# A change to a kernel

A Trainium2 kernel in Tile. Each change is traced through the code before it is run; then its result is given, and at the end why.

## The reference

~~~python
import numpy as np
import jax
import jax.numpy as jnp
def _softmax(x, axis=-1):
    return jax.nn.softmax(x, axis=axis)
def _gelu(x):
    return jax.nn.gelu(x, approximate=True)
def _silu(x):
    return jax.nn.silu(x)
def _sigmoid(x):
    return jax.nn.sigmoid(x)
def _layernorm(x, axis=-1, eps=1e-05):
    m = jnp.mean(x, axis=axis, keepdims=True)
    v = jnp.var(x, axis=axis, keepdims=True)
    return (x - m) / jnp.sqrt(v + eps)
def _scatter_add(tgt, idx, src, axis=0):
    return tgt.at[idx].add(src)
def _segment_sum(src, seg, n):
    return jax.ops.segment_sum(src, seg, n)
kernel_name = 'mk_prb_d1_jaxref_r2_11a9bf'
def setup_inputs(seed: int=0):
    np.random.seed(seed)
    _w = jnp.asarray
    def _L0_attn_setup():
        import jax, jax.numpy as jnp
        import numpy as np
        B, S, E = (2, 1024, 512)
        H, W_SIZE = (16, 128)
        D = E // H
        key = jax.random.key(seed)
        ks = jax.random.split(key, 7)
        std = 1.0 / np.sqrt(E)
        return {'x': jax.random.normal(ks[0], (B, S, E), dtype=jnp.float32), 'Wq': jax.random.normal(ks[1], (E, E), dtype=jnp.float32) * std, 'bq': jax.random.normal(ks[2], (E,), dtype=jnp.float32) * std, 'Wk': jax.random.normal(ks[3], (E, E), dtype=jnp.float32) * std, 'bk': jax.random.normal(ks[4], (E,), dtype=jnp.float32) * std, 'Wv': jax.random.normal(ks[5], (E, E), dtype=jnp.float32) * std, 'bv': jax.random.normal(ks[6], (E,), dtype=jnp.float32) * std}
    _L0_attn_in = _L0_attn_setup()
    def _L0_ffn_setup():
        import math
        import jax, jax.numpy as jnp
        import numpy as np
        CAPACITY_FACTOR = 1.25
        key = jax.random.key(seed)
        ks = jax.random.split(key, 5)
        B, S, H, F, E = (4, 2048, 512, 512, 32)
        scale_in = 1.0 / math.sqrt(H)
        scale_mid = 1.0 / math.sqrt(F)
        return {'x': jax.random.normal(ks[0], (B, S, H), dtype=jnp.float32), 'w_router': jax.random.normal(ks[1], (H, E), dtype=jnp.float32) * scale_in, 'w_gate': jax.random.normal(ks[2], (E, H, F), dtype=jnp.float32) * scale_in, 'w_up': jax.random.normal(ks[3], (E, H, F), dtype=jnp.float32) * scale_in, 'w_down': jax.random.normal(ks[4], (E, F, H), dtype=jnp.float32) * scale_mid}
    _L0_ffn_in = _L0_ffn_setup()
    _d = {'L0_attn_x': _L0_attn_in['x'], 'L0_attn_Wq': _L0_attn_in['Wq'], 'L0_attn_bq': _L0_attn_in['bq'], 'L0_attn_Wk': _L0_attn_in['Wk'], 'L0_attn_bk': _L0_attn_in['bk'], 'L0_attn_Wv': _L0_attn_in['Wv'], 'L0_attn_bv': _L0_attn_in['bv'], 'L0_ffn_w_router': _L0_ffn_in['w_router'], 'L0_ffn_w_gate': _L0_ffn_in['w_gate'], 'L0_ffn_w_up': _L0_ffn_in['w_up'], 'L0_ffn_w_down': _L0_ffn_in['w_down']}
    _x0 = _d['L0_attn_x']
    _d['L0_attn_x'] = jax.random.normal(jax.random.fold_in(jax.random.key(seed), 1), (8, 1024, 512), dtype=_x0.dtype)
    del _x0
    return _d
def reference(L0_attn_x, L0_attn_Wq, L0_attn_bq, L0_attn_Wk, L0_attn_bk, L0_attn_Wv, L0_attn_bv, L0_ffn_w_router, L0_ffn_w_gate, L0_ffn_w_up, L0_ffn_w_down):
    def _L0_attn_ref(x, Wq, bq, Wk, bk, Wv, bv):
        import jax, jax.numpy as jnp
        import numpy as np
        B, S, E = (2, 1024, 512)
        H, W_SIZE = (16, 128)
        D = E // H
        b, s, e = x.shape
        scale = jnp.float32(D) ** (-0.5)
        q = (x @ Wq.T + bq).reshape(b, H, s, D)
        k = (x @ Wk.T + bk).reshape(b, H, s, D)
        v = (x @ Wv.T + bv).reshape(b, H, s, D)
        i = jnp.arange(s)[:, None]
        j = jnp.arange(s)[None, :]
        mask = (j >= i - W_SIZE) & (j < i + W_SIZE)
        qk = jnp.einsum('bhid,bhjd->bhij', q, k)
        scores = jnp.where(mask, qk, 0.0) * scale
        probs = jax.nn.softmax(scores, axis=-1)
        out = jnp.einsum('bhij,bhjd->bhid', probs, v)
        out = out.transpose(0, 2, 1, 3).reshape(b, s, e)
        return out
    def _L0_ffn_ref(x, w_router, w_gate, w_up, w_down):
        import math
        import jax, jax.numpy as jnp
        import numpy as np
        CAPACITY_FACTOR = 1.25
        B, S, H = x.shape
        E = w_gate.shape[0]
        T = B * S
        C = int(math.ceil(CAPACITY_FACTOR * T / E))
        xt = x.reshape(T, H)
        logits = xt @ w_router
        probs = jax.nn.softmax(logits, axis=-1)
        top1 = jnp.argmax(probs, axis=-1)
        gate = jnp.take_along_axis(probs, top1[:, None], axis=1)[:, 0]
        onehot = jax.nn.one_hot(top1, E, dtype=jnp.int32)
        pos = jnp.cumsum(onehot, axis=0)[jnp.arange(T), top1] - 1
        accepted = pos < C
        slot = jnp.where(accepted, top1 * C + pos, E * C)
        buf = jnp.zeros((E * C + 1, H), dtype=x.dtype).at[slot].set(xt)
        buf = buf[:E * C].reshape(E, C, H)
        g = jnp.einsum('ech,ehf->ecf', buf, w_gate)
        u = jnp.einsum('ech,ehf->ecf', buf, w_up)
        y = jnp.einsum('ecf,efh->ech', jax.nn.silu(g) * u, w_down)
        out_tok = y.reshape(E * C, H)[jnp.clip(slot, 0, E * C - 1)]
        out_tok = jnp.where(accepted[:, None], out_tok * gate[:, None], 0.0)
        return (xt + out_tok).reshape(B, S, H)
    x = L0_attn_x
    xn = _layernorm(x, axis=-1)
    x = x + _L0_attn_ref(xn, L0_attn_Wq, L0_attn_bq, L0_attn_Wk, L0_attn_bk, L0_attn_Wv, L0_attn_bv) + _L0_ffn_ref(xn, L0_ffn_w_router, L0_ffn_w_gate, L0_ffn_w_up, L0_ffn_w_down)
    return x
_drawn_inputs = setup_inputs
def setup_inputs(seed=0):
    import zlib
    import numpy as np
    out = dict(_drawn_inputs(seed))
    spreads = {}
    factors = {'L0_attn_Wq': 2.833, 'L0_attn_bq': 8.0, 'L0_attn_bk': 8.0, 'L0_attn_bv': 8.0}
    for name, (base, spread) in spreads.items():
        noise = np.random.default_rng([zlib.crc32(name.encode()), seed]).standard_normal(out[name].shape)
        drawn = base * np.exp(spread * noise) if base else spread * noise
        out[name] = jnp.asarray(drawn.astype(out[name].dtype))
    for name, factor in factors.items():
        out[name] = (out[name] * factor).astype(out[name].dtype)
    return out
~~~

## The kernel

This version passes the check below.

~~~python
from contextlib import ExitStack
import concourse.bass as bass
import concourse.tile as tile
from concourse import mybir
from concourse.masks import make_identity
from concourse._compat import with_exitstack
F32 = mybir.dt.float32
F32R = mybir.dt.float32r
I32 = mybir.dt.int32
AF = mybir.ActivationFunctionType
ALU = mybir.AluOpType
AX = mybir.AxisListType
PSUM = bass.MemoryType.PSUM
DRAM = bass.MemoryType.DRAM
P = 128
D = 32
LN_EPS = 1e-5
FAR = float(1 << 22)
@with_exitstack
def kernel_body(
    ctx: ExitStack,
    tc: tile.TileContext,
    x: bass.AP,
    wqkv: list,
    bqk: bass.AP,
    bv: bass.AP,
    w_router: bass.AP,
    w_gate: bass.AP,
    w_up: bass.AP,
    w_down: bass.AP,
    out: bass.AP,
    B: int,
):
    nc = tc.nc
    T, E = x.shape
    S = T // B
    NE = w_router.shape[1]
    FF = w_gate.shape[2]
    NT = S // P
    KC = E // P
    FC = FF // P
    NCK = E // D
    TPB = P // NCK
    U = 512
    NU = T // U
    PU = U // P
    HS = NT // 2
    C = -(-5 * T // (4 * NE))
    QN = -(-C // P)
    QROWS = [min(P, C - q * P) for q in range(QN)]
    ROWS = P * NE * QN
    scale = D ** -0.5
    const = ctx.enter_context(tc.tile_pool(name="const", bufs=1))
    dram = ctx.enter_context(tc.tile_pool(name="dram", bufs=1, space=DRAM))
    xn_d = dram.tile([T, E], F32, name="xn_d")
    tab_d = dram.tile([ROWS, 2], I32, name="tab_d")
    ident = const.tile([P, P], F32, name="ident")
    make_identity(nc, ident)
    ones = const.tile([P, P], F32, name="ones")
    nc.gpsimd.memset(ones, 1.0)
    eps = const.tile([P, 1], F32, name="eps")
    nc.gpsimd.memset(eps, LN_EPS)
    mask = const.tile([P, 3 * P], F32, name="mask")
    nc.gpsimd.memset(mask, 1.0)
    nc.gpsimd.affine_select(
        out=mask[:, 0:P], in_=mask[:, 0:P], pattern=[[1, P]], compare_op=ALU.is_ge,
        fill=0.0, base=0, channel_multiplier=-1,
    )
    nc.gpsimd.affine_select(
        out=mask[:, 2 * P :], in_=mask[:, 2 * P :], pattern=[[-1, P]], compare_op=ALU.is_gt,
        fill=0.0, base=0, channel_multiplier=1,
    )
    tri = mask[:, 0:P]
    eid = const.tile([P, NE], F32, name="eid")
    nc.gpsimd.iota(
        eid, pattern=[[1, NE]], base=-NE, channel_multiplier=0, allow_small_or_imprecise_dtypes=True
    )
    pair = const.tile([P, B * NT, 2], I32, name="pair")
    pair_f = pair.bitcast(F32)
    nc.gpsimd.iota(pair[:, :, 0], pattern=[[P, B * NT]], base=0, channel_multiplier=1)
    row_i = const.tile([P, B * NT], I32, name="row_i")
    count = const.tile([P, NE], F32, name="count")
    nc.gpsimd.memset(count, 0.0)
    far_keys = const.tile([P, HS, 2, 2], F32, name="far_keys")
    nc.gpsimd.memset(far_keys, float(S - 3 * P))
    nc.gpsimd.memset(far_keys[:, 0, :, 0], float(S - 2 * P))
    nc.gpsimd.memset(far_keys[:, HS - 1, :, 1], float(S - 2 * P))
    tab = const.tile([P, NE * QN, 2], I32, name="tab")
    nc.gpsimd.memset(tab, 0)
    nc.gpsimd.iota(tab[:, :, 0], pattern=[[1, NE * QN]], base=T, channel_multiplier=NE * QN)
    tab_rows = tab_d.rearrange("(p r) c -> p r c", p=P)
    def load_raw(pool, w, name):
        t = pool.tile([P, KC, E], F32, tag="raw", name=f"raw_{name}")
        nc.sync.dma_start(out=t, in_=w.rearrange("(k p) f -> p k f", p=P))
        return t
    def split(pool, tag, name, raw):
        hi = pool.tile([P, KC, E], F32R, tag=f"{tag}h", name=f"{name}_h")
        lo = pool.tile([P, KC, E], F32R, tag=f"{tag}l", name=f"{name}_l")
        for h in range(2):
            ks = slice(h * KC // 2, (h + 1) * KC // 2)
            nc.scalar.copy(hi[:, ks], raw[:, ks])
            nc.vector.tensor_sub(lo[:, ks], raw[:, ks], hi[:, ks].bitcast(F32))
        return hi, lo
    with ExitStack() as ph:
        wp = ph.enter_context(tc.tile_pool(name="wqkv", bufs=1))
        xp = ph.enter_context(tc.tile_pool(name="xp", bufs=2))
        xtp = ph.enter_context(tc.tile_pool(name="xtp", bufs=1))
        stg = ph.enter_context(tc.tile_pool(name="stg", bufs=2))
        stk = ph.enter_context(tc.tile_pool(name="stk", bufs=2))
        vp = ph.enter_context(tc.tile_pool(name="vp", bufs=2))
        prob = ph.enter_context(tc.tile_pool(name="prob", bufs=2))
        ptp = ph.enter_context(tc.tile_pool(name="ptp", bufs=1))
        rout = ph.enter_context(tc.tile_pool(name="rout", bufs=1))
        small = ph.enter_context(tc.tile_pool(name="small", bufs=3))
        ps_s = ph.enter_context(tc.tile_pool(name="ps_s", bufs=3, space=PSUM))
        ps_t = ph.enter_context(tc.tile_pool(name="ps_t", bufs=2, space=PSUM))
        ps_o = ph.enter_context(tc.tile_pool(name="ps_o", bufs=1, space=PSUM))
        ps_m = ph.enter_context(tc.tile_pool(name="ps_m", bufs=2, space=PSUM))
        waiting = []
        turn = [0]
        def later(fn, turns):
            waiting.append((turn[0] + turns, fn))
        def tick():
            turn[0] += 1
            for item in [w for w in waiting if w[0] <= turn[0]]:
                waiting.remove(item)
                item[1]()
        mv_of = {}
        def load_x(b, t, name):
            xt = xp.tile([P, E], F32, tag="x", name=f"{name}_{b}_{t}")
            nc.sync.dma_start(out=xt, in_=x[b * S + t * P : b * S + (t + 1) * P, :])
            return xt
        def stats(b, tiles):
            if b not in mv_of:
                mv_of[b] = small.tile([P, NT, 2], F32, tag="mv", name=f"mv_{b}", bufs=2)
            xt = load_x(b, tiles[0], "xs")
            for t in tiles:
                nxt = load_x(b, t + 1, "xs") if t < tiles[-1] else None
                yield
                st = small.tile([P, 6], F32, tag="st", name=f"st_{b}_{t}")
                nc.vector.bn_stats(st, xt)
                nc.vector.bn_aggr(mv_of[b][:, t, :], st)
                xt = nxt
            ts = slice(tiles[0], tiles[-1] + 1)
            yield
            nc.scalar.activation(mv_of[b][:, ts, 1], mv_of[b][:, ts, 1], AF.Sqrt, bias=eps)
            yield
            nc.vector.reciprocal(mv_of[b][:, ts, 1], mv_of[b][:, ts, 1])
        def norm(b, tiles):
            mv = mv_of[b]
            xt = load_x(b, tiles[0], "xl")
            store = None
            for t in tiles:
                if store:
                    store()
                nxt = load_x(b, t + 1, "xl") if t < tiles[-1] else None
                yield
                xn = xp.tile([P, E], F32, tag="xn", name=f"xn_{b}_{t}")
                nc.vector.tensor_scalar(
                    xn, xt, mv[:, t, 0:1], mv[:, t, 1:2], ALU.subtract, ALU.mult
                )
                nc.gpsimd.tensor_add(xt, xt, xn)
                rows = slice(b * S + t * P, b * S + (t + 1) * P)
                def store(rows=rows, xn=xn, xt=xt):
                    nc.sync.dma_start(out=xn_d[rows, :], in_=xn)
                    nc.sync.dma_start(out=out[rows, :], in_=xt)
                xt = nxt
            yield
            store()
            normed[0] += len(tiles)
        normed = [0]
        def layer_norm(b, tiles):
            yield from stats(b, tiles)
            yield from norm(b, tiles)
        TR, MM = 109, 216
        def all_norms():
            for b in range(1, B):
                yield from layer_norm(b, range(NT))
        norms = all_norms()
        w_sb = []
        routes = []
        lg_of = {}
        qk_of, v_of = {}, {}
        xh = xtp.tile([P, KC, U], F32R, name="xh")
        xl = xtp.tile([P, KC, U], F32R, name="xl")
        xn_of = {}
        def load_xn(u, t):
            if u < NU:
                xn = xp.tile([P, E], F32, tag="xr", name=f"xr_{u}_{t}")
                nc.sync.dma_start(out=xn, in_=xn_d[u * U + t * P : u * U + (t + 1) * P, :])
                xn_of[u, t] = xn
        def transposes(u, t):
            if u < NU:
                xn = xn_of.pop((u, t))
                pt = ps_m.tile([P, KC, P], F32, tag="m", name=f"ptx_{u}_{t}")
                for k in range(KC):
                    nc.tensor.transpose(pt[:, k, :], xn[:, k * P : (k + 1) * P], ident)
                ts = slice(t * P, (t + 1) * P)
                nc.vector.tensor_copy(xh[:, :, ts], pt)
                nc.vector.tensor_sub(xl[:, :, ts], pt, xh[:, :, ts].bitcast(F32))
        def need(u):
            while normed[0] < (u + 1) * U // P and u < NU:
                next(norms, None)
        def project(u):
            b, n0 = u * U // S, u * U % S // P
            if u == 0:
                for t in range(PU):
                    load_xn(0, t)
                    yield 0
                    transposes(0, t)
                    yield 3 * MM
            if b not in lg_of:
                lg_of[b] = rout.tile([P, NT, NE], F32, tag="lg", name=f"lg_{b}", bufs=2)
            pl = ps_m.tile([2 * NE, U], F32, tag="m", name=f"pl_{u}")
            for k in range(KC):
                for j, r in enumerate((xh, xl)):
                    nc.tensor.matmul(
                        pl, wr_sb[:, k, :], r[:, k, :],
                        start=(k == 0 and j == 0), stop=(k == KC - 1 and j == 1),
                    )
                if k % 2:
                    yield 4 * MM
            lt = stg.tile([2 * NE, U], F32, tag="vs", name=f"lt_{u}", bufs=1)
            nc.scalar.copy(lt, pl)
            qk_of[u] = []
            for i in range(2):
                qk_d = dram.tile([2, E, U], F32, name=f"qk_{u}_{i}")
                qk_of[u].append(qk_d)
                wh, wl = w_sb[i]
                for cb in range(KC):
                    fs = slice(cb * P, (cb + 1) * P)
                    pm = ps_m.tile([P, U], F32, tag="m", name=f"pm_{u}_{i}_{cb}")
                    for k in range(KC):
                        for j, (l, r) in enumerate(((wh, xh), (wh, xl), (wl, xh))):
                            nc.tensor.matmul(
                                pm, l[:, k, fs], r[:, k, :],
                                start=(k == 0 and j == 0), stop=(k == KC - 1 and j == 2),
                            )
                        if k == KC - 1:
                            st = stg.tile([P, 2, U], F32R, tag="st", name=f"st_{u}_{i}_{cb}")
                            bias = bqk_sb[:, i, cb : cb + 1]
                            nc.vector.tensor_scalar_add(st[:, 0], pm, bias)
                            nc.vector.scalar_tensor_tensor(
                                st[:, 1], pm, bias, st[:, 0].bitcast(F32), ALU.add, ALU.subtract
                            )
                            later(lambda o=qk_d[:, fs, :].rearrange("h p t -> p h t"), s=st.bitcast(F32):
                                  nc.sync.dma_start(out=o, in_=s), 2)
                        yield 3 * MM
            pg = ps_m.tile([P, PU, 2, NE], F32, tag="m", name=f"pg_{u}")
            for t in range(PU):
                nc.tensor.transpose(
                    pg[:, t].rearrange("p h e -> p (h e)"), lt[:, t * P : (t + 1) * P],
                    ident[: 2 * NE, : 2 * NE],
                )
            lg = lg_of[b][:, n0 : n0 + PU, :]
            nc.scalar.copy(lg, pg[:, :, 1, :])
            nc.vector.tensor_tensor(lg, lg, pg[:, :, 0, :], ALU.add)
            yield 3 * MM
            need(u + 1)
            wh, wl = w_sb[2]
            v_d = dram.tile([U, E], F32, name=f"v_{u}")
            v_of[u] = v_d
            for t in range(PU):
                load_xn(u + 1, t)
                ts = slice(t * P, (t + 1) * P)
                pm = ps_m.tile([P, E], F32, tag="m", name=f"pv_{u}_{t}")
                for k in range(KC):
                    for j, (l, r) in enumerate(((xh, wh), (xh, wl), (xl, wh))):
                        nc.tensor.matmul(
                            pm, l[:, k, ts], r[:, k, :],
                            start=(k == 0 and j == 0), stop=(k == KC - 1 and j == 2),
                        )
                    if k == KC - 1:
                        vs = stg.tile([P, E], F32, tag="vs", name=f"vs_{u}_{t}", bufs=1)
                        nc.vector.tensor_tensor(vs, pm, bv_sb, ALU.add)
                        later(lambda o=v_d[ts, :], s=vs: nc.sync.dma_start(out=o, in_=s), 2)
                    yield 3 * MM
                transposes(u + 1, t)
                yield KC * TR
            if n0 + PU == NT:
                routes.append(route(b))
        def route(b):
            lg = lg_of.pop(b)
            def wide(v):
                return v.unsqueeze(2).to_broadcast([P, NT, NE])
            red = small.tile([P, NT], F32, tag="red", name=f"red_{b}")
            nc.vector.tensor_reduce(red, lg, AX.X, ALU.max)
            yield
            pr = rout.tile([P, NT, NE], F32, tag="pr", name=f"pr_{b}")
            nc.gpsimd.tensor_tensor(pr, lg, wide(red), ALU.subtract)
            yield
            nc.scalar.activation(pr, pr, AF.Exp)
            yield
            nc.vector.tensor_reduce(red, pr, AX.X, ALU.add)
            yield
            nc.vector.reciprocal(red, red)
            nc.gpsimd.tensor_tensor(pr, pr, wide(red), ALU.mult)
            yield
            gate = small.tile([P, NT], F32, tag="gate", name=f"gate_{b}")
            nc.vector.tensor_reduce(gate, pr, AX.X, ALU.max)
            cols = slice(b * NT, (b + 1) * NT)
            nc.gpsimd.tensor_copy(pair_f[:, cols, 1], gate)
            hot = rout.tile([P, NT, NE], F32, tag="hot", name=f"hot_{b}")
            eids = eid.unsqueeze(1).to_broadcast([P, NT, NE])
            yield
            nc.vector.tensor_tensor(hot, pr, wide(gate), ALU.is_equal)
            nc.gpsimd.tensor_tensor(hot, hot, eids, ALU.mult)
            yield
            top = small.tile([P, NT], F32, tag="top", name=f"top_{b}")
            nc.vector.tensor_reduce(top, hot, AX.X, ALU.min)
            yield
            nc.vector.tensor_tensor(hot, eids, wide(top), ALU.is_equal)
            yield
            before = rout.tile([P, NT, NE], F32, tag="before", name=f"before_{b}")
            nc.gpsimd.tensor_copy(before[:, 0, :], count)
            for t in range(1, NT):
                nc.gpsimd.tensor_add(before[:, t, :], before[:, t - 1, :], hot[:, t - 1, :])
            nc.gpsimd.tensor_add(count, before[:, NT - 1, :], hot[:, NT - 1, :])
            yield
            yield
            ps = ps_m.tile([P, NT, NE], F32, tag="m", name=f"pos_{b}")
            psf = ps.rearrange("p t e -> p (t e)")
            nc.tensor.matmul(psf, tri, hot.rearrange("p t e -> p (t e)"), start=True, stop=False)
            nc.tensor.matmul(psf, ones, before.rearrange("p t e -> p (t e)"), start=False, stop=True)
            nc.vector.tensor_tensor(hot, hot, ps, ALU.mult)
            yield
            pos = small.tile([P, NT], F32, tag="pos", name=f"pos_{b}")
            nc.vector.tensor_reduce(pos, hot, AX.X, ALU.add)
            yield
            nq = NE * QN
            row = small.tile([P, NT], F32, tag="row", name=f"row_{b}")
            add = small.tile([P, QN + 1, NT], F32, tag="add", name=f"add_{b}")
            for q in range(1, QN):
                nc.vector.tensor_scalar(
                    add[:, q], pos, q * P + 0.5, float(1 - P * nq), ALU.is_gt, ALU.mult
                )
            nc.vector.tensor_scalar(add[:, QN], pos, C + 0.5, FAR, ALU.is_gt, ALU.mult)
            nc.vector.tensor_scalar_mul(add[:, 0], pos, float(nq))
            nc.vector.tensor_scalar_mul(row, top, float(QN))
            yield
            for q in range(QN + 1):
                nc.gpsimd.tensor_add(row, row, add[:, q])
            nc.gpsimd.tensor_copy(row_i[:, cols], row)
            for t in range(b * NT, (b + 1) * NT):
                yield
                nc.gpsimd.indirect_dma_start(
                    out=tab_d[:, :],
                    out_offset=bass.IndirectOffsetOnAxis(ap=row_i[:, t : t + 1], axis=0),
                    in_=pair[:, t, :],
                    in_offset=None,
                    bounds_check=ROWS - 1,
                    oob_is_err=False,
                )
        class Pair:
            pass
        def g_of(s, g):
            h, t = g // 2, g % 2 * HS + s
            return h, t, max(t - 1, 0), min(t + 2, NT)
        def fetch(n):
            u, t = n // PU, n % PU
            pr = Pair()
            pr.n = n
            pr.raw = []
            for i, parts in enumerate(((0, 0, 1), (0, 1, 0))):
                raw = stk.tile([3 * D, NCK, P], F32, tag="raw", name=f"raw_{n}_{i}")
                src = qk_of[u][i][:, :, t * P : (t + 1) * P].rearrange("h (c d) t -> h d c t", d=D)
                for s, part in enumerate(parts):
                    nc.sync.dma_start(out=raw[s * D : (s + 1) * D], in_=src[part])
                pr.raw.append(raw)
            pr.v = vp.tile([P, 2 * NT, D], F32, tag="v", name=f"v_{n}", bufs=3)
            nc.sync.dma_start(
                out=pr.v,
                in_=v_of[u][t * P : (t + 1) * P, :].rearrange(
                    "(hb ti) (c d) -> (ti c) hb d", ti=TPB, d=D
                ),
            )
            return pr
        def relay(pr, piece):
            i, h = piece % 2, piece // 2
            if h == 0:
                o = stk.tile([3 * D, 2 * NT, P], F32R, tag=f"qk{i}", name=f"qk_{pr.n}_{i}")
                pr.qk.append(o)
            src = pr.raw[i].rearrange("p c (hb ti) -> p hb ti c", ti=TPB)
            dst = pr.qk[i].rearrange("p hb (ti c) -> p hb ti c", ti=TPB)
            hs = slice(h * NT, (h + 1) * NT)
            nc.vector.tensor_copy(dst[:, hs], src[:, hs])
        def far_values(pr):
            v4 = pr.v.rearrange("p (h t) d -> p t h d", h=2)
            rest = vp.tile([P, HS, 2, 2, D], F32, tag="rest", name=f"rest_{pr.n}", bufs=1)
            def r(t):
                return rest[:, t % HS, :, t // HS, :]
            add = nc.gpsimd.tensor_add
            nc.gpsimd.tensor_copy(r(NT - 3), v4[:, NT - 1])
            for t in range(NT - 4, -1, -1):
                add(r(t), r(t + 1), v4[:, t + 2])
            nc.gpsimd.tensor_copy(r(NT - 2), v4[:, 0])
            for t in range(2, NT - 2):
                add(r(t), r(t), r(NT - 2))
                add(r(NT - 2), r(NT - 2), v4[:, t - 1])
            add(r(NT - 1), r(NT - 2), v4[:, NT - 3])
            pr.rest = rest
        def far_sums(pr):
            ps = ps_m.tile([P, HS * 4 * D], F32, tag="m", name=f"psr_{pr.n}")
            nc.tensor.matmul(
                ps, ones, pr.rest.rearrange("p s h f d -> p (s h f d)"), start=True, stop=True
            )
            pr.rs = vp.tile([P, HS * 4, D], F32, tag="rs", name=f"rs_{pr.n}")
            nc.scalar.copy(pr.rs, ps.rearrange("p (a d) -> p a d", d=D))
        W3 = 3 * P
        def scores(pr, s, g):
            h, t, j0, j1 = g_of(s, g)
            w = (j1 - j0) * P
            if g == 0:
                pr.p[s] = prob.tile([P, 4, W3], F32, tag="p", name=f"p_{pr.n}_{s}", bufs=3)
                pr.mx[s] = small.tile([P, 4], F32, tag="mx", name=f"mx_{pr.n}_{s}")
            ps = ps_s.tile([P, W3], F32, tag="s", name=f"s_{pr.n}_{s}_{g}")
            nc.tensor.matmul(
                ps[:, :w], pr.qk[0][:, h * NT + t, :], pr.qk[1][:, h * NT + j0 : h * NT + j1, :],
                start=True, stop=True,
            )
            m0 = (j0 - t + 1) * P
            nc.vector.tensor_tensor_reduce(
                pr.p[s][:, g, W3 - w : W3], ps[:, :w], mask[:, m0 : m0 + w],
                scale=scale, scalar=0.0, op0=ALU.mult, op1=ALU.max,
                accum_out=pr.mx[s][:, g : g + 1],
            )
            if g == 3:
                nc.vector.tensor_scalar_mul(pr.nm[:, s * 4 : s * 4 + 4], pr.mx[s], -1.0)
        def exps(pr, s, g):
            _, _, j0, j1 = g_of(s, g)
            w = (j1 - j0) * P
            pg = pr.p[s][:, g, W3 - w : W3]
            c = slice(s * 4 + g, s * 4 + g + 1)
            nc.scalar.activation(pg, pg, AF.Exp, bias=pr.nm[:, c], accum_out=pr.den[:, c])
        PTN = [2, 3, 3, 2, 1]
        def roles(s):
            yield -1, (s - 1 if s else HS), (2 if s > 1 else s), (range(4) if s else (1, 3))
            yield 0, s, (0, 1, 1, 1)[s], range(4)
            yield 1, s + 1, 0, (range(4) if s < HS - 1 else (0, 2))
        last_filled = [NU * PU]
        def transposed(pr, s, r):
            dj, k, place, gs = list(roles(s))[r]
            if pr.pT is None:
                pr.pT = [
                    ptp.tile([P, 4, n * P], F32, tag=f"pT{i}", name=f"pT_{pr.n}_{i}")
                    for i, n in enumerate(PTN)
                ]
            pt = ps_t.tile([P, 4, P], F32, tag="t", name=f"t_{pr.n}_{s}_{r}")
            for g in gs:
                _, t, j0, j1 = g_of(s, g)
                c = W3 - (j1 - t - dj) * P
                nc.tensor.transpose(pt[:, g, :], pr.p[s][:, g, c : c + P], ident)
            g0, gd = gs[0], gs[1] - gs[0]
            o = pr.pT[k][:, g0::gd, place * P : (place + 1) * P]
            copy = nc.vector.tensor_copy if r == 1 and pr.n >= last_filled[0] else nc.scalar.copy
            copy(o, pt[:, g0::gd, :])
        def values(pr, k):
            if pr.o is None:
                pr.o = ps_o.tile([P, HS * P], F32, tag="o", name=f"o_{pr.n}")
            n = PTN[k]
            for g in range(4):
                h, half = g // 2, g % 2
                j = k + half * HS if k < HS else HS - half
                q0 = max(k - 1, 0) if k < HS else (HS - 1) * (1 - half)
                nc.tensor.matmul(
                    pr.o[g * D : (g + 1) * D, q0 * P : (q0 + n) * P],
                    pr.v[:, h * NT + j, :], pr.pT[k][:, g, :],
                    start=(k == 0), stop=(k == HS), skip_group_check=True,
                    tile_position=(0, g * D),
                )
        def finish_a(pr):
            pr.oT = vp.tile([P, HS * P], F32, tag="oT", name=f"oT_{pr.n}", bufs=1)
            nc.scalar.copy(pr.oT, pr.o)
            nc.scalar.activation(pr.em, pr.nm, AF.Exp)
            den = pr.den
            ef = small.tile([P, HS * 4], F32, tag="ef", name=f"ef_{pr.n}")
            nc.gpsimd.tensor_tensor(ef, pr.em, far_keys.rearrange("p s h f -> p (s h f)"), ALU.mult)
            nc.gpsimd.tensor_add(den, den, ef)
            wide = [P, HS * 4, D]
            nc.gpsimd.tensor_tensor(pr.rs, pr.rs, pr.em.unsqueeze(2).to_broadcast(wide), ALU.mult)
        def finish_b(pr):
            pr.rd = small.tile([P, HS * 4], F32, tag="rd", name=f"rd_{pr.n}")
            nc.vector.reciprocal(pr.rd, pr.den)
            ps = ps_m.tile([P, HS * 4, D], F32, tag="m", name=f"av_{pr.n}")
            for s in range(HS):
                nc.tensor.transpose(
                    ps[:, s * 4 : s * 4 + 4, :].rearrange("p g d -> p (g d)"),
                    pr.oT[:, s * P : (s + 1) * P], ident,
                )
            wide = [P, HS * 4, D]
            nc.vector.tensor_tensor(pr.rs, ps, pr.rs, ALU.add)
            nc.gpsimd.tensor_tensor(pr.rs, pr.rs, pr.rd.unsqueeze(2).to_broadcast(wide), ALU.mult)
            o = pr.rs.rearrange("p (a f) d -> p a f d", f=2)
            bs = pr.base.rearrange("p (f s) (h d) -> p f (s h) d", f=2, d=D)
            for f in range(2):
                nc.gpsimd.tensor_add(bs[:, f], bs[:, f], o[:, :, f, :])
            later(lambda o=pr.rows, s=pr.base: nc.sync.dma_start(out=o, in_=s), 6)
        def load_base(pr):
            n = pr.n
            b, hp = n // NT, n % NT
            pr.rows = out[b * S : (b + 1) * S, hp * 2 * D : (hp + 1) * 2 * D].rearrange(
                "(t p) d -> p t d", p=P
            )
            pr.base = vp.tile([P, NT, 2 * D], F32, tag="base", name=f"base_{n}", bufs=2)
            nc.sync.dma_start(out=pr.base, in_=pr.rows)
        first = layer_norm(0, range(PU))
        for _ in range(PU):
            next(first)
        raws = []
        for i, w in enumerate(wqkv[:2]):
            raws.append(load_raw(stk, w, i))
        for _ in first:
            tick()
        for _ in range(3):
            tick()
        bqk_sb = const.tile([P, 2, KC], F32, name="bqk_sb")
        nc.sync.dma_start(out=bqk_sb, in_=bqk)
        bv_sb = const.tile([P, E], F32, name="bv_sb")
        nc.sync.dma_start(out=bv_sb, in_=bv.unsqueeze(0).to_broadcast([P, E]))
        wr_raw = rout.tile([P, KC, NE], F32, tag="pr", name="wr_raw")
        nc.sync.dma_start(out=wr_raw, in_=w_router.rearrange("(k p) e -> p k e", p=P))
        nc.sync.dma_start(out=tab_rows, in_=tab)
        for i in range(2):
            w_sb.append(split(wp, f"w{i}", f"w{i}", raws[i]))
        w_sb.append(split(wp, "w2", "w2", load_raw(stk, wqkv[2], 2)))
        wr_sb = const.tile([P, KC, 2 * NE], F32R, name="wr_sb")
        nc.vector.tensor_copy(wr_sb[:, :, :NE], wr_raw)
        nc.vector.tensor_sub(wr_sb[:, :, NE:], wr_raw, wr_sb[:, :, :NE].bitcast(F32))
        rest_ln = layer_norm(0, range(PU, NT))
        for _ in project(0):
            tick()
            next(rest_ln, None)
        for _ in rest_ln:
            tick()
        for _ in range(4):
            tick()
        NPR = NU * PU
        steps = [(n, s) for n in range(NPR) for s in range(HS)]
        pairs = {}
        done = [0]
        def projects():
            for u in range(1, NU):
                yield from project(u)
                done[0] = u
        fill = projects()
        unit_cost = PU * KC * TR + (KC * (2 * KC + PU) + 2 + KC) * 3 * MM
        left = [unit_cost * (NU - 1)]
        credit = [0.0]
        def filled():
            ns = next(fill, None)
            tick()
            if ns is None:
                credit[0] = 0.0
                if last_filled[0] == NPR:
                    last_filled[0] = max(pairs) + 1
                return False
            credit[0] -= ns
            left[0] -= ns
            return True
        def pace(i):
            tick()
            u = done[0] + 1
            this = max(left[0] - unit_cost * (NU - 1 - u), 0.0)
            steps_u = max(HS * PU * u - 7 - i, 1)
            steps_all = max(HS * PU * (NU - 1) - 7 - i, 1)
            credit[0] += max(left[0] / steps_all, this / steps_u) / 4
            while credit[0] > 0 and filled():
                pass
        def begin(n):
            if n < NPR:
                while done[0] < n // PU:
                    filled()
                    if done[0] == n // PU:
                        for _ in range(4):
                            tick()
                pr = pairs[n] = fetch(n)
                pr.p, pr.mx = {}, {}
                pr.pT = pr.o = None
                pr.qk = []
                pr.den = small.tile([P, HS * 4], F32, tag="den", name=f"den_{n}")
                pr.nm = small.tile([P, HS * 4], F32, tag="nm", name=f"nm_{n}")
                pr.em = small.tile([P, HS * 4], F32, tag="em", name=f"em_{n}")
        def relays(n, pieces):
            if n < NPR:
                for i in pieces:
                    relay(pairs[n], i)
        def at(i):
            return pairs[steps[i][0]], steps[i][1]
        def scores_at(i, gs):
            if i < len(steps):
                for g in gs:
                    scores(*at(i), g)
        def exps_at(i, gs):
            if i < len(steps):
                for g in gs:
                    exps(*at(i), g)
        ordered = ctx.enter_context(ExitStack())
        ordered.enter_context(tc.manual_schedule())
        last = len(steps) - 1
        def values_at(i):
            for lag, sv, ks in ((1, 3, (2, 4)), (2, 3, (3,)), (1, 1, (0,)), (1, 2, (1,))):
                if 0 <= i - lag <= last and steps[i - lag][1] == sv:
                    pv, _ = at(i - lag)
                    for k in ks:
                        values(pv, k)
                    if ks == (3,):
                        finish_a(pv)
        begin(0)
        relays(0, range(4))
        begin(1)
        relays(1, range(1))
        for i in range(2):
            scores_at(i, range(4))
        exps_at(0, range(4))
        for i in range(len(steps) + 5):
            n, s = steps[min(i, last)]
            live = i <= last
            if live:
                pr, _ = at(i)
                if s == 0:
                    far_values(pr)
                if s == 2:
                    begin(n + 2)
                    load_base(pr)
                    relays(n + 1, (3,))
                scores_at(i + 2, (0,))
                pace(i)
                exps_at(i + 1, (0,))
            values_at(i)
            if not live:
                tick()
            if live:
                transposed(pr, s, 0)
                exps_at(i + 1, (1,))
                scores_at(i + 2, (1,))
                if s == 3:
                    far_sums(pr)
                pace(i)
                if s == 3:
                    relays(n + 2, (0,))
                if s < 2:
                    relays(n + 1, (1 + s,))
                transposed(pr, s, 1)
                exps_at(i + 1, (2,))
                scores_at(i + 2, (2,))
                pace(i)
                for _ in range(4 if i < 6 else i * 3 % 4 < 3):
                    next(norms, None)
                transposed(pr, s, 2)
                exps_at(i + 1, (3,))
                scores_at(i + 2, (3,))
                pace(i)
                if routes and next(routes[0], 0) == 0:
                    routes.pop(0)
            if 0 <= i - 3 <= last and steps[i - 3][1] == HS - 1:
                finish_b(pairs.pop(steps[i - 3][0]))
        for r in routes:
            for _ in r:
                tick()
        for _ in range(8):
            tick()
        ordered.close()
    with ExitStack() as ph:
        wsp = ph.enter_context(tc.tile_pool(name="wsp", bufs=2))
        gat = ph.enter_context(tc.tile_pool(name="gat", bufs=2))
        act = ph.enter_context(tc.tile_pool(name="act", bufs=2))
        ps_x = ph.enter_context(tc.tile_pool(name="ps_x", bufs=2, space=PSUM))
        ps_h = ph.enter_context(tc.tile_pool(name="ps_h", bufs=2, space=PSUM))
        ps_y = ph.enter_context(tc.tile_pool(name="ps_y", bufs=2, space=PSUM))
        slots = act.tile([P, NE * QN, 2], I32, tag="slots", name="slots", bufs=1)
        nc.sync.dma_start(out=slots, in_=tab_rows)
        gates = slots.bitcast(F32)
        near = act.tile([P, NE * QN], I32, tag="near", name="near", bufs=1)
        nc.vector.tensor_scalar_min(near, slots[:, :, 0], float(T - 1))
        def gather(e):
            tiles = []
            for name, src in (("xg", xn_d), ("bs", out)):
                t = gat.tile([P, QN, E], F32, tag=name, name=f"{name}_{e}")
                for q, n in enumerate(QROWS):
                    s = e * QN + q
                    nc.gpsimd.indirect_dma_start(
                        out=t[:n, q, :],
                        out_offset=None,
                        in_=src[:, :],
                        in_offset=bass.IndirectOffsetOnAxis(ap=near[:n, s : s + 1], axis=0),
                        bounds_check=T - 1,
                        oob_is_err=False,
                    )
                tiles.append(t)
            return tiles
        def inputs(e, xg):
            xh = act.tile([P, KC, C], F32R, tag="xh", name=f"exh_{e}")
            xl = act.tile([P, KC, C], F32R, tag="xl", name=f"exl_{e}")
            for k in range(KC):
                pt = ps_x.tile([P, C], F32, tag="x", name=f"px_{e}_{k}")
                for q, n in enumerate(QROWS):
                    nc.tensor.transpose(
                        pt[:, q * P : q * P + n], xg[:n, q, k * P : (k + 1) * P], ident[:n, :n]
                    )
                nc.scalar.copy(xh[:, k, :], pt)
                nc.vector.tensor_sub(xl[:, k, :], pt, xh[:, k, :].bitcast(F32))
            return xh, xl
        srcs = [(e, i) for e in range(NE) for i in range(3)]
        ws = (w_gate, w_up, w_down)
        raw_of, w_of = {}, {}
        def load_w(m):
            if m < len(srcs):
                e, i = srcs[m]
                raw_of[m] = load_raw(wsp, ws[i][e], f"e{e}_{i}")
        def split_w(m):
            if m < len(srcs):
                e, i = srcs[m]
                w_of[m] = split(wsp, f"ew{i}", f"ew{e}_{i}", raw_of.pop(m))
        got = {0: gather(0)}
        for m in range(3):
            load_w(m)
            split_w(m)
        load_w(3)
        load_w(4)
        xT = {0: inputs(0, got[0][0])}
        got[1] = gather(1)
        for e in range(NE):
            xh, xl = xT.pop(e)
            bs = got.pop(e)[1]
            wg, wu, wd = (w_of.pop(e * 3 + i) for i in range(3))
            hh = act.tile([P, FC, C], F32R, tag="hh", name=f"hh_{e}")
            hl = act.tile([P, FC, C], F32R, tag="hl", name=f"hl_{e}")
            for f in range(FC):
                fs = slice(f * P, (f + 1) * P)
                pgu = []
                for name, (wh, wl) in (("g", wg), ("u", wu)):
                    ps = ps_h.tile([P, C], F32, tag=name, name=f"p{name}_{e}_{f}")
                    for k in range(KC):
                        for j, (l, r) in enumerate(((wh, xh), (wh, xl), (wl, xh))):
                            nc.tensor.matmul(
                                ps, l[:, k, fs], r[:, k, :],
                                start=(k == 0 and j == 0), stop=(k == KC - 1 and j == 2),
                            )
                    pgu.append(ps)
                sg = act.tile([P, C], F32, tag="sg", name=f"sg_{e}_{f}")
                nc.scalar.activation(sg, pgu[0], AF.Silu)
                nc.vector.tensor_tensor(sg, pgu[1], sg, ALU.mult)
                nc.scalar.copy(hh[:, f, :], sg)
                nc.vector.tensor_sub(hl[:, f, :], sg, hh[:, f, :].bitcast(F32))
                if f < 3:
                    m = e * 3 + 3 + f
                    split_w(m)
                    load_w(m + 2)
            if e + 1 < NE:
                xT[e + 1] = inputs(e + 1, got[e + 1][0])
            for q, n in enumerate(QROWS):
                s = e * QN + q
                py = ps_y.tile([P, E], F32, tag="y", name=f"py_{e}_{q}")
                for f in range(FC):
                    for j, (l, r) in enumerate(((hh, wd[0]), (hh, wd[1]), (hl, wd[0]))):
                        nc.tensor.matmul(
                            py[:n, :], l[:, f, q * P : q * P + n], r[:, f, :],
                            start=(f == 0 and j == 0), stop=(f == FC - 1 and j == 2),
                        )
                yo = act.tile([P, E], F32, tag="yo", name=f"yo_{e}_{q}", bufs=QN)
                nc.vector.scalar_tensor_tensor(
                    yo[:n, :], py[:n, :], gates[:n, s, 1:2], bs[:n, q, :], ALU.mult, ALU.add
                )
                nc.gpsimd.indirect_dma_start(
                    out=out[:, :],
                    out_offset=bass.IndirectOffsetOnAxis(ap=slots[:n, s, 0:1], axis=0),
                    in_=yo[:n, :],
                    in_offset=None,
                    bounds_check=T - 1,
                    oob_is_err=False,
                )
            if e + 2 < NE:
                got[e + 2] = gather(e + 2)
def kernel(**inputs):
    import numpy as np
    import concourse.bacc as bacc
    from concourse.bass_utils import run_bass_kernel_spmd
    def given(name):
        return np.asarray(inputs["L0_" + name])
    def by_chunk(v):
        return v.reshape(-1, P).T
    x = given("attn_x")
    B, S, E = x.shape
    arrays = {
        "x": x.reshape(B * S, E),
        "wq": given("attn_Wq").T,
        "wk": given("attn_Wk").T,
        "wv": given("attn_Wv").T,
        "bqk": np.stack([by_chunk(given(f"attn_b{n}")) for n in "qk"], axis=1),
        "bv": given("attn_bv"),
        "w_router": given("ffn_w_router"),
        "w_gate": given("ffn_w_gate"),
        "w_up": given("ffn_w_up"),
        "w_down": given("ffn_w_down"),
    }
    arrays = {f"in_{n}_dram": np.ascontiguousarray(a) for n, a in arrays.items()}
    nc = bacc.Bacc("TRN2", target_bir_lowering=False, num_devices=1)
    args = [
        nc.dram_tensor(n, a.shape, mybir.dt.from_np(a.dtype), kind="ExternalInput").ap()
        for n, a in arrays.items()
    ]
    out = nc.dram_tensor("out_0_dram", (B * S, E), F32, kind="ExternalOutput").ap()
    with tile.TileContext(nc) as tc:
        kernel_body(
            tc, args[0], args[1:4], *args[4:], out, B
        )
    r = run_bass_kernel_spmd(nc, [arrays], core_ids=[0])
    return r.results[0]["out_0_dram"].reshape(B, S, E)
~~~

## The check

Each version is built for the chip and then run in the instruction-level simulator with its race detector on. The run must end, and the outputs must be finite and agree with the reference within bounds. A version can fail by a data race, a semaphore race, a deadlock, NaN or inf, wrong values, a read of memory that it has not written, or a refusal by the build. The simulator fills memory that was never written with NaN and refuses most reads of bytes that still belong to an earlier tile. Tile gives a tile its slot at its first write; tiles of one tag take their slots in the order in which the code first writes them, while other ready work may be reordered; a deadlock over slots is found when the kernel is built. The race detector takes semaphore waits and drains, with what follows from them, as order. Queue order serves between TensorE's matmuls and transposes, except in the row-tile case below; on another engine it does not order a compute instruction's write after an earlier compute instruction's read, whatever the distance. It also counts as data races, when nothing orders them, two engines on one PSUM bank and 32-partition quadrant, reads included; two matmuls from different row tiles of one tiling mode into one bank and quadrant; and two Pool instructions in which different Q7 cores both read or both write the same 16 partitions, the cores being counted from each operand's start partition. A wait on an engine's compute instruction covers its earlier compute instructions. Most reads of SBUF or PSUM bytes last written under another tensor's name are refused, padding included.

## Change 1, to the kernel above

~~~diff
--- before.py
+++ after.py
@@ -85,9 +85,6 @@
     nc.gpsimd.memset(far_keys, float(S - 3 * P))
     nc.gpsimd.memset(far_keys[:, 0, :, 0], float(S - 2 * P))
     nc.gpsimd.memset(far_keys[:, HS - 1, :, 1], float(S - 2 * P))
-    tab = const.tile([P, NE * QN, 2], I32, name="tab")
-    nc.gpsimd.memset(tab, 0)
-    nc.gpsimd.iota(tab[:, :, 0], pattern=[[1, NE * QN]], base=T, channel_multiplier=NE * QN)
     tab_rows = tab_d.rearrange("(p r) c -> p r c", p=P)
     def load_raw(pool, w, name):
         t = pool.tile([P, KC, E], F32, tag="raw", name=f"raw_{name}")
@@ -127,7 +124,7 @@
                 item[1]()
         mv_of = {}
         def load_x(b, t, name):
-            xt = xp.tile([P, E], F32, tag="x", name=f"{name}_{b}_{t}")
+            xt = xp.tile([P, E], F32, tag="x", name=f"{name}_{b}_{t}", bufs=3)
             nc.sync.dma_start(out=xt, in_=x[b * S + t * P : b * S + (t + 1) * P, :])
             return xt
         def stats(b, tiles):
@@ -244,7 +241,7 @@
                                 st[:, 1], pm, bias, st[:, 0].bitcast(F32), ALU.add, ALU.subtract
                             )
                             later(lambda o=qk_d[:, fs, :].rearrange("h p t -> p h t"), s=st.bitcast(F32):
-                                  nc.sync.dma_start(out=o, in_=s), 2)
+                                  nc.sync.dma_start(out=o, in_=s), 4)
                         yield 3 * MM
             pg = ps_m.tile([P, PU, 2, NE], F32, tag="m", name=f"pg_{u}")
             for t in range(PU):
@@ -273,17 +270,17 @@
                     if k == KC - 1:
                         vs = stg.tile([P, E], F32, tag="vs", name=f"vs_{u}_{t}", bufs=1)
                         nc.vector.tensor_tensor(vs, pm, bv_sb, ALU.add)
-                        later(lambda o=v_d[ts, :], s=vs: nc.sync.dma_start(out=o, in_=s), 2)
+                        later(lambda o=v_d[ts, :], s=vs: nc.sync.dma_start(out=o, in_=s), 4)
                     yield 3 * MM
                 transposes(u + 1, t)
-                yield KC * TR
+                yield KC * TR + (6 * MM if t == PU - 1 else 0)
             if n0 + PU == NT:
                 routes.append(route(b))
         def route(b):
             lg = lg_of.pop(b)
             def wide(v):
                 return v.unsqueeze(2).to_broadcast([P, NT, NE])
-            red = small.tile([P, NT], F32, tag="red", name=f"red_{b}")
+            red = small.tile([P, NT], F32, tag="red", name=f"red_{b}", bufs=1)
             nc.vector.tensor_reduce(red, lg, AX.X, ALU.max)
             yield
             pr = rout.tile([P, NT, NE], F32, tag="pr", name=f"pr_{b}")
@@ -296,7 +293,7 @@
             nc.vector.reciprocal(red, red)
             nc.gpsimd.tensor_tensor(pr, pr, wide(red), ALU.mult)
             yield
-            gate = small.tile([P, NT], F32, tag="gate", name=f"gate_{b}")
+            gate = small.tile([P, NT], F32, tag="gate", name=f"gate_{b}", bufs=1)
             nc.vector.tensor_reduce(gate, pr, AX.X, ALU.max)
             cols = slice(b * NT, (b + 1) * NT)
             nc.gpsimd.tensor_copy(pair_f[:, cols, 1], gate)
@@ -306,7 +303,7 @@
             nc.vector.tensor_tensor(hot, pr, wide(gate), ALU.is_equal)
             nc.gpsimd.tensor_tensor(hot, hot, eids, ALU.mult)
             yield
-            top = small.tile([P, NT], F32, tag="top", name=f"top_{b}")
+            top = small.tile([P, NT], F32, tag="top", name=f"top_{b}", bufs=1)
             nc.vector.tensor_reduce(top, hot, AX.X, ALU.min)
             yield
             nc.vector.tensor_tensor(hot, eids, wide(top), ALU.is_equal)
@@ -324,12 +321,12 @@
             nc.tensor.matmul(psf, ones, before.rearrange("p t e -> p (t e)"), start=False, stop=True)
             nc.vector.tensor_tensor(hot, hot, ps, ALU.mult)
             yield
-            pos = small.tile([P, NT], F32, tag="pos", name=f"pos_{b}")
+            pos = small.tile([P, NT], F32, tag="pos", name=f"pos_{b}", bufs=1)
             nc.vector.tensor_reduce(pos, hot, AX.X, ALU.add)
             yield
             nq = NE * QN
-            row = small.tile([P, NT], F32, tag="row", name=f"row_{b}")
-            add = small.tile([P, QN + 1, NT], F32, tag="add", name=f"add_{b}")
+            row = small.tile([P, NT], F32, tag="row", name=f"row_{b}", bufs=1)
+            add = small.tile([P, QN + 1, NT], F32, tag="add", name=f"add_{b}", bufs=1)
             for q in range(1, QN):
                 nc.vector.tensor_scalar(
                     add[:, q], pos, q * P + 0.5, float(1 - P * nq), ALU.is_gt, ALU.mult
@@ -494,7 +491,7 @@
             bs = pr.base.rearrange("p (f s) (h d) -> p f (s h) d", f=2, d=D)
             for f in range(2):
                 nc.gpsimd.tensor_add(bs[:, f], bs[:, f], o[:, :, f, :])
-            later(lambda o=pr.rows, s=pr.base: nc.sync.dma_start(out=o, in_=s), 6)
+            later(lambda o=pr.rows, s=pr.base: nc.sync.dma_start(out=o, in_=s), 12)
         def load_base(pr):
             n = pr.n
             b, hp = n // NT, n % NT
@@ -519,6 +516,9 @@
         nc.sync.dma_start(out=bv_sb, in_=bv.unsqueeze(0).to_broadcast([P, E]))
         wr_raw = rout.tile([P, KC, NE], F32, tag="pr", name="wr_raw")
         nc.sync.dma_start(out=wr_raw, in_=w_router.rearrange("(k p) e -> p k e", p=P))
+        tab = stg.tile([P, NE * QN, 2], I32, tag="vs", name="tab", bufs=1)
+        nc.gpsimd.memset(tab, 0)
+        nc.gpsimd.iota(tab[:, :, 0], pattern=[[1, NE * QN]], base=T, channel_multiplier=NE * QN)
         nc.sync.dma_start(out=tab_rows, in_=tab)
         for i in range(2):
             w_sb.append(split(wp, f"w{i}", f"w{i}", raws[i]))
@@ -543,7 +543,7 @@
                 yield from project(u)
                 done[0] = u
         fill = projects()
-        unit_cost = PU * KC * TR + (KC * (2 * KC + PU) + 2 + KC) * 3 * MM
+        unit_cost = PU * KC * TR + 6 * MM + (KC * (2 * KC + PU) + 2 + KC) * 3 * MM
         left = [unit_cost * (NU - 1)]
         credit = [0.0]
         def filled():
@@ -644,7 +644,7 @@
                 exps_at(i + 1, (2,))
                 scores_at(i + 2, (2,))
                 pace(i)
-                for _ in range(4 if i < 6 else i * 3 % 4 < 3):
+                for _ in range(4 if i < 6 else i * 6 % 7 < 6):
                     next(norms, None)
                 transposed(pr, s, 2)
                 exps_at(i + 1, (3,))
@@ -657,7 +657,7 @@
         for r in routes:
             for _ in r:
                 tick()
-        for _ in range(8):
+        while waiting:
             tick()
         ordered.close()
     with ExitStack() as ph:
~~~

### Trace

**Step 1. Hunks in order.**
1. `tab` leaves `const`.
2. `load_x`: tag `x` gets `bufs=3`.
3. The `st` store (q/k) is deferred 4 turns, was 2.
4. The `vs` store is deferred 4, was 2. The last transpose yield of a unit costs 6*MM more.
5. `red`, `gate`, `top`, `pos`, `row`, `add` go from 3 slots to 1.
6. The `base` store is deferred 12, was 6.
7. `tab` is now a tile of `stg` tag `vs`.
8. `unit_cost` gains 6*MM.
9. Norms run on 6 of 7 steps, was 3 of 4.
10. The tail runs `while waiting: tick()`.

Sizes: NT=8, KC=4, PU=4, NU=16, HS=4, NPR=64, C=320, QN=3.

**Step 2. SBUF space, first phase, bytes per partition.**
- `const`: ident 512, ones 512, eps 32, mask 1536, eid 128, pair 512, row_i 256, count 128, far_keys 64, bqk 32, bv 2048, wr 1024 = 6784.
- `wqkv` 49152. `xp` 7*2048 = 14336. `xtp` 16384. `stg` 2048+8192 = 10240. `stk` 16384+32768 = 49152.
- `vp` 6144+2048+4096+2048+4096 = 18432. `prob` 18432. `ptp` 11*2048 = 22528. `rout` 2048+3*1024 = 5120.
- `small`: mv 128, st 96, five one-slot tags 160, add 128, mx 96, five 64-byte tags at three slots 960 = 1568.

The sum is 212128. The Trainium skill's SBUF page gives about 208 KiB usable, so about 700 bytes remain. The change adds 2048 and frees 768+320+256 = 1344, a net growth of 704. It fits, narrowly.

**Step 3. `tab` in tag `vs`.** `memset` and `iota` on Pool write it, then `nc.sync.dma_start(out=tab_rows, in_=tab)` reads it at once in the code. The next tile of the tag is `lt_0` in `project(0)`, first written after that DMA is traced. Its slot wait therefore has an earlier reader to wait for. All 768 bytes are written under the name `tab` before they are read. `ordered` has not begun here.

**Step 4. Does a `vs` tile find its single slot held by a store not yet issued?** Inside `manual_schedule` that could deadlock. Let `vs_t` be written at turn T, store due at T+4. After `yield 3 * MM` the turn is T+1; after the transposes yield, T+2; next k=0 gives T+3; k=1 gives T+4 and the store is issued. `vs_{t+1}` is written two yields later. At the end of a unit: T+1, T+2, then `project(u+1)` yields at k=1 (T+3) and at k=3 (T+4, store issued). Only the following `next` reaches `nc.scalar.copy(lt, pl)`. It is exact but in time, and ticks from `pace` only bring the store nearer.

**Step 5. `st`, two slots.** Written at k=3, then T+1, and the next cb's k=0,1,2 give T+4. The store precedes even the next `st`, so a second slot is spare.

**Step 6. Can `fetch` read `v_of[u]` before its last store is traced?** `begin(n+2)` for n+2=4u runs at i=16u-6, before that step's first `pace`. With done reached inside `begin`, done comes at T+3 and four more ticks follow: safe. With done reached in `pace`, `filled` ticks after `next`, giving at least T+3, so one more tick is required for the last store, though `fetch(4u)` reads only the first 128 rows of `v_of[u]`.

The costs: one unit yields 1728+49*648+1744+1296 = 36520, while `unit_cost` is 1744+1296+54*648 = 38032. The 1512 difference is the two router yields, counted as if five; it leaves residue 1512u in `this` when unit u ends, so pacing runs ahead, and later units finish earlier.

For u=1 the floor `left/steps_all/4` is about 595 per pace. Before the final transpose yield `this` is 1512+1732 = 3244, so a pace adds at most about 811. The yield takes 436+1296 = 1732, leaving a debt of at least 921. At 595 per pace, two paces must pass: T+3, then T+4 with the store issued before done is set.

For u=2, `this` is 4756, at most 1189 per pace, debt at least 543, next pace up to 756. One pace may do: its tick is T+3, and `filled`'s own tick after `next` is T+4, still before `begin`. For u=4 the residue 6048 out of 42568 is reached with about two steps left before step 16u-7, so several paces follow. For u=15 residue 22680 of 59200 leaves about nine steps. The extra 6*MM and the residue make an early `begin` unlikely; what closes the question is that `fetch(4u)` reads none of the last store's rows.

For u=0, `project(0)` ends at T+2, then `for _ in range(4): tick()` passes T+4 before `begin(0)`.

**Step 7. `base`, two slots.** `finish_b(n)` runs at the end of i=4n+6, turn T, due T+12. Steps 4n+7, 4n+8 and 4n+9 have four `pace` calls each, so the last pace of 4n+9 reaches T+12 and issues the store. The load of `base_{n+2}` into that slot is at i=4n+10 (`if s == 2`). It fits exactly. The last such case: n=61, `finish_b` at 250, ticks through 253, `base_63` at 254, all live steps. Different pairs write different rows or columns of `out`, so the later store clobbers nothing.

**Step 8. Tail.** Non-live steps tick once. `while waiting` then drains the stores of the last pairs before `ordered.close()`, so phase two's gathers from `out` follow every store in the trace. Each tick advances `turn`, so the loop ends. Eight ticks would not have been enough to rely on; the new loop has no count.

**Step 9. Route tags with one slot.** Each is allocated once per route, and `routes[0]` is exhausted before the next starts. Every reader of `red_b`, such as the Pool `wide(red)` multiply, precedes `red_{b+1}` in code. About 23 yields are needed, while routes arrive some 32 steps apart.

**Step 10. Norm pace and `x`.** `store()` comes before the next `load_x`, so `xt`, `nxt` and the pending one fit three slots. `need(u + 1)` still forces a batch's norms before its use, so `out` and `xn_d` are written before `load_base` and `load_xn`. For `project(0)`, `rest_ln` has 11 yields against 35 earlier ones, so normed is 8. Altered interleaving in `ps_m` leaves at most one open project tile beside tiles finished where they start.

**Step 11. Weighing.** No fault is found. The riskiest access is the `base_{n+2}` load at 4n+10 against the 12-turn store, closed by the fourth `pace(i)` of step 4n+9. Remaining doubt is the roughly 700 spare bytes. The forecast is that the version should pass.

Verdict before the run: it passes the check (chance of passing: 89 in 100).

### Result

The version passed the check.

## Why change 1 passed

A near version gave wrong values:

~~~text
output 0 (8, 1024, 512): relative error 2.908e-02 (under 2e-2 is asked for); farthest at (7, 149, 498): -0.95639967918396 for 2.746349573135376
~~~

From that version to this one:

~~~diff
--- before.py
+++ after.py
@@ -274,5 +274,5 @@
                     yield 3 * MM
                 transposes(u + 1, t)
-                yield KC * TR
+                yield KC * TR + (6 * MM if t == PU - 1 else 0)
             if n0 + PU == NT:
                 routes.append(route(b))
@@ -544,5 +544,5 @@
                 done[0] = u
         fill = projects()
-        unit_cost = PU * KC * TR + (KC * (2 * KC + PU) + 2 + KC) * 3 * MM
+        unit_cost = PU * KC * TR + 6 * MM + (KC * (2 * KC + PU) + 2 + KC) * 3 * MM
         left = [unit_cost * (NU - 1)]
         credit = [0.0]
@@ -645,5 +645,5 @@
                 scores_at(i + 2, (2,))
                 pace(i)
-                for _ in range(4 if i < 6 else i * 3 % 4 < 3):
+                for _ in range(4 if i < 6 else i * 6 % 7 < 6):
                     next(norms, None)
                 transposed(pr, s, 2)
@@ -658,5 +658,5 @@
             for _ in r:
                 tick()
-        for _ in range(8):
+        while waiting:
             tick()
         ordered.close()
~~~

It holds because every deferred store of `base` is issued before its slot is refilled and before phase two reads `out`. The easiest place to break is the last pair. `finish_b(63)` runs at the end of i = 258 and calls `later(..., 12)`. The loop ends at i = 260, which gives two ticks. With `for _ in range(8)` the total is 10, short of 12, unless a route is still running. Unit 15 ends some steps before i = 233 and a route takes 23 calls, so `routes` should be empty by then. The lambda would then never be called and the DMA never traced, so no tile dependency can restore it. `while waiting: tick()` has no fixed count and drains it.

The near version's message fits. Batch 7, column 498 lies in head pair 498 // 64 = 7, so n = 7*8 + 7 = 63. Finite but wrong values are what `out` gives when it keeps x plus `xn` and the attention term is missing. The message names only the farthest element, so the pair is inferred.

A 6-turn delay met the same eight ticks safely. That nothing waiting in `waiting` is issued unless ticked comes from the code.

On a chip. No chip run of this version is shown, and a pass in the simulator leaves that open.

The trace in hindsight. The forecast was right. Step 8 decided it, naming the tail loop and the stores of the last pairs, but it said eight ticks were not enough "to rely on" without the count: 2 + 8 = 10 against 12. Step 10 is false in "against 35 earlier ones": `project(0)` makes 8 + 2 + 32 + 1 = 43 yields before `need(u + 1)`, which only widens the margin. The weighing put the `base_{n+2}` load first, exact at 12 ticks; the near run instead points at the tail. The pass settles for this version that the tiles fit, though not the exact sum of 212128 bytes, and that the v fetch comes in time; whether the `6 * MM` term was needed is not run on its own.

To carry over. When stores are deferred by a count of turns and that count grows, count the ticks left after the last deferral up to the end of the schedule, because a store that is never issued leaves no dependency to catch it.
